# A change to a kernel

A Trainium2 kernel in raw Bass for eight cores. Each change is traced through the code before it is run; then its result is given, and at the end why.

## The inputs

From the reference program:

~~~python
kernel_name = 'mk_recurrent_d1_jaxref_2048_70be0d'
~~~

The reference program's inputs, by name, type and shape, before any split over the cores:

~~~text
L0_attn_x: float32 [4, 4096, 2048]
L0_attn_wq_down: float32 [1536, 2048]
L0_attn_wq_up: float32 [2048, 1536]
L0_attn_wq_rope: float32 [1024, 1536]
L0_attn_q_norm_w: float32 [1536]
L0_attn_wkv_down: float32 [512, 2048]
L0_attn_kv_norm_w: float32 [512]
L0_attn_wkv_up: float32 [4096, 512]
L0_attn_wk_rope: float32 [64, 2048]
L0_attn_wo: float32 [2048, 2048]
L0_ffn_gate_w: float32 [5632, 2048]
L0_ffn_up_w: float32 [5632, 2048]
L0_ffn_down_w: float32 [2048, 5632]
L0_ffn_gate_s: float32 [5632]
L0_ffn_up_s: float32 [5632]
L0_ffn_down_s: float32 [2048]
~~~

## The kernel

This version passes the check below. Parts that the changes do not touch are left out, as marked.

~~~python
import math
import numpy as np
import ml_dtypes
from contextlib import ExitStack
import concourse.bass as bass
import concourse.mybir as mybir
from concourse.bass_utils import run_bass_kernel_spmd
F32 = mybir.dt.float32
BF16 = mybir.dt.bfloat16
AF = mybir.ActivationFunctionType
ALU = mybir.AluOpType
AX = mybir.AxisListType
BF = ml_dtypes.bfloat16
B_, S, D = 4, 4096, 2048
NH, DN, DR, DV = 16, 128, 64, 128
QR, KVR, INTER = 1536, 512, 5632
NDC = D // 128
NRQ = QR // 128
NRKV = KVR // 128
NIC = INTER // 128
# ... lines 21 to 24 left out
OWN = S // 2
NB = OWN // 128
VS = 132
# ... lines 28 to 43 left out
    ev, od = list(range(0, DR, 2)), list(range(1, DR, 2))
# ... lines 45 to 71 left out
        rows = np.concatenate([own, oth])
# ... lines 73 to 89 left out
    def wait_ge(self, sem, n):
        if n > self.passed.get(sem.name, 0):
            self.e.wait_ge(sem, n)
            self.passed[sem.name] = n
class Tally:
    def __init__(self, sem, step=1):
        self.sem, self.step, self.n = sem, step, 0
    def up(self, ins):
        ins.then_inc(self.sem, self.step)
        self.n += self.step
        return self.n
def rank(keys):
    return {k: i + 1 for i, k in enumerate(keys)}
def r3(ap2d, nchunks):
    return ap2d.rearrange("p (a f) -> p a f", a=nchunks)
LAG = 6
NP, NPT = 4, 8
BORDER = [15, 0, 14, 1, 13, 2, 12, 3, 11, 4, 10, 5, 9, 6, 8, 7]
CSEQ = [0, 1, 4, 2, 5, 3, 6, 7]
ENGINES = 5
def build():
# ... lines 111 to 125 left out
    down_d = dt("downP", [4 * 128, NIC * 512], F32, ein)
    qnw_d = dt("qnw", [128, NRQ], F32, ein)
    kvnw_d = dt("kvnw", [128, NRKV], F32, ein)
    gs_d = dt("gs", [128, NIC], F32, ein)
    us_d = dt("us", [128, NIC], F32, ein)
# ... lines 131 to 136 left out
    qpscr = dt("qpscr", [8 * 128, OWN], BF16, "Internal")
    oscr = dt("oscr", [4 * 128, NH * 512], BF16, "Internal")
    qscr = dt("qscr", [NH * 128, OWN], BF16, "Internal")
    kscr = dt("kscr", [NH * 128, S], BF16, "Internal")
    vscr = dt("vscr", [NH * 128, 32 * VS], BF16, "Internal")
    hscr = dt("hscr", [2 * 128, NIC * 1024], BF16, "Internal")
    with ExitStack() as gctx:
        sbt = lambda n, sh, d: gctx.enter_context(nc.sbuf_tensor(n, sh, d))
        sem = lambda n: gctx.enter_context(nc.semaphore(n))
        sems = lambda n, k: [sem(f"{n}{i}") for i in range(k)]
        i16 = sbt("i16", [128, 128], BF16)
        i32 = sbt("i32", [128, 128], F32)
# ... lines 149 to 155 stand in the diff
        qx = right("qx", [128, NRQ * OWN], BF16)
        qraw = qx
        wctx = gctx.enter_context(ExitStack())
# ... lines 159 to 173 left out
        with ExitStack() as ctx:
            sb = lambda n, sh, d: ctx.enter_context(nc.sbuf_tensor(n, sh, d))
            ps = lambda n, sh, d: ctx.enter_context(nc.psum_tensor(n, sh, d))
# ... lines 177 to 193 left out
            rt = [sb(f"rt{i}", [64, 512], F32) for i in range(2)]
# ... lines 195 to 199 left out
            unit_in, consts_in, kvw_in, qw_in = sem("a_unit_in"), sem("a_consts_in"), sem("a_kvw_in"), sems("a_qw_in", 4)
            x_in, xt_in, cs_in = sems("a_x_in", 5), sems("a_xt_in", 4), sems("a_cs_in", 2)
            xn_out, kv_out = sems("a_xn_out", 2), sem("a_kv_out")
            job_done, sum_done = sem("a_job_done"), sem("a_sum_done")
            xn_done, sq_done, add_done = sem("a_xn_done"), sem("a_sq_done"), sem("a_add_done")
            ones_set, ln_set, t_mm = sem("a_ones_set"), sem("a_ln_set"), sem("a_t_mm")
            freed, freed_act = sem("a_freed"), sem("a_freed_act")
# ... lines 207 to 213 stand in the diff
                A = lambda n, t: ("L1", n, t)
                B = lambda n, t: ("L2", n, t)
                T = lambda n, t: ("T", n, t)
                def weave(jobs, at):
                    out, j = [], 0
                    for ev_ in jobs:
                        out.append(ev_)
                        if ev_[0] == "job":
                            out += at.get(j, [])
# ... lines 223 to 234 stand in the diff
                ev += weave(kv(0), {0: [T(1, 0)], 1: [A(1, 2), B(1, 2)], 2: [T(1, 1)], 3: [A(1, 3), B(1, 3)], 4: [T(1, 2)]})
# ... lines 236 to 244 stand in the diff
                return ev
            EV = sched()
            kinds = lambda *k: [e for e in EV if e[0] in k]
            JOB = rank([(n,) + j for _, n, j in kinds("job")])
            LASTJOB = {n: max(v for k, v in JOB.items() if k[0] == n) for n in range(8)}
            SQ = rank([(n,) + j for _, n, j in kinds("job") if j[0] != "kr"])
            ADD = rank([(n,) + j for _, n, j in kinds("job") if j[0] != "kr" and j[1] > 0])
            RING = []
            for ev_ in EV:
                if ev_[0] == "job" and ev_[2][0] != "kv":
                    RING.append((ev_[1],) + ev_[2])
                elif ev_[0] == "T":
# ... lines 257 to 263 stand in the diff
                if k < 0:
                    return
                if by_act(RING[k]):
                    g.wait_ge(freed_act, FREED[RING[k]])
                else:
                    g.wait_ge(freed, FREED[RING[k]])
# ... lines 270 to 307 left out
            def bank(n, job):
                return ps_kv[job[1]] if job[0] == "kv" else ps_mm[SLOT[(n,) + job] % 3]
            @blk.sync
            def a_sync(e):
                g = Gate(e)
# ... lines 313 to 318 stand in the diff
                    g.wait_ge(xn_done, XN[n, t])
                    place_free(g, n)
                    e.dma_start_transpose(out=r3(xt[n % 2][:], NDC)[:, :, t * 128:(t + 1) * 128],
                                          in_=xn[(n * 4 + t) % 2][:]).then_inc(xt_in[t], 16)
                for t in range(4):
                    g.wait_ge(xt_in[t], 16 * (8 - len(TURNED)))
                e.nop().then_inc(stage_done, 1)
            @blk.gpsimd
            def a_gp(e):
# ... lines 328 to 332 left out
                for z in range(4):
                    cols = slice(z * 384, (z + 1) * 384)
# ... lines 335 to 366 left out
            def a_tensor(e):
# ... lines 368 to 370 left out
                for ev_ in EV:
# ... lines 372 to 408 left out
                    elif ev_[0] == "qc":
# ... lines 410 to 412 left out
                        for tt in range(4):
                            mm = e.matmul(ps_st[:, tt:tt + 1], accq[:, tt * 128:(tt + 1) * 128], ones[:, 0:1],
                                          start=True, stop=True)
                        mm.then_inc(sum_done, 1)
                g.wait_ge(job_done, len(JOB))
                g.wait_ge(sum_done, len(SUM))
                e.nop().then_inc(stage_done, 1)
            @blk.vector
            def a_vec(e):
                g = Gate(e)
                chain = Tally(a_chain)
# ... lines 424 to 430 stand in the diff
                        tt = n * 4 + t
                        sl = tt % 2
                        g.wait_ge(x_in[XSLOT[tt]], XCOUNT[tt])
                        g.wait_ge(xn_done, XN[n, t] - 2)
                        for k in range(4):
                            st = chain.up(e.bn_stats(st6[sl][:, k * 6:(k + 1) * 6], xb[XSLOT[tt]][:, k * 512:(k + 1) * 512]))
                        e.wait_ge(a_chain, st)
# ... lines 438 to 445 left out
                    elif ev_[0] == "T":
                        _, n, t = ev_
                        place_free(g, n)
                        for j in (0, 2):
                            k = SLOT[n, "t", 4 * t + j]
                            g.wait_ge(t_mm, TMM[n, "t", 4 * t + j])
                            e.tensor_copy(r3(xt[n % 2][:], NDC)[:, 4 * j:4 * j + 4, t * 128:(t + 1) * 128],
                                          r3(ps_mm[k % 3][:], 4)).then_inc(freed, 1)
                    elif ev_[0] == "job":
# ... lines 455 to 468 stand in the diff
                            g.wait_ge(kro_set, n)
# ... lines 470 to 476 stand in the diff
                        g.wait_ge(n_root, QIDX[ev_[1]])
                        e.wait_ge(a_chain, chain.up(e.reciprocal(uq[1][:], uq[0][:])))
                        e.wait_ge(a_chain, chain.up(e.tensor_scalar(scq[:, c * 4:(c + 1) * 4], uq[1][:], SCALE, None,
                                                                    ALU.mult, ALU.bypass)))
                    elif ev_[0] == "ka":
                        n = ev_[1]
                        g.wait_ge(rb_done, KVJ[n])
                        e.wait_ge(a_chain, chain.up(e.reciprocal(rb[:], rb[:])))
# ... lines 485 to 494 left out
            def a_scalar(e):
# ... lines 496 to 508 left out
                for ev_ in EV:
# ... lines 510 to 545 left out
                    elif ev_[0] == "job":
# ... lines 547 to 549 left out
                        nm, r = job
# ... lines 551 to 554 left out
                        if r == 0:
                            dst = acck if nm == "kv" else accq
                            g.wait_ge(sum_done, (SUM["kc", n - 1] if n > 0 else 0) if nm == "kv" else PASTQ[n])
                        else:
                            dst = sq[r % 2]
                            g.wait_ge(add_done, SQP[(n,) + job])
# ... lines 561 to 566 stand in the diff
                g.wait_ge(sq_done, len(SQ))
                g.wait_ge(freed_act, N_FREED_ACT)
                g.wait_ge(rb_done, 8)
                g.wait_ge(n_root, 4)
                e.nop().then_inc(stage_done, 1)
        hd = [right("hd0", [128, S + 32 * VS + 2 * OWN], BF16), None]
        gu_w = [right("gu0", [128, 2 * D], BF16), None]
        rx = right("rx", [128, 4096], F32)
        kk, vv, qn, qp, gw, uw = ([None] * 2 for _ in range(6))
        def head_views(i):
            a, b, c = S, S + 32 * VS, S + 32 * VS + OWN
            kk[i], vv[i], qn[i], qp[i] = hd[i][:, 0:a], hd[i][:, a:b], hd[i][:, b:c], hd[i][:, c:c + OWN]
# ... lines 579 to 585 stand in the diff
            kvcn = sb("kvcn", [128, NRKV * S], BF16)
            stv = [sb(f"stv{k}", [128, 8 * VS], BF16) for k in range(4)]
# ... lines 588 to 592 left out
            qp_out = sems("r_qp_out", 2)
# ... lines 594 to 605 left out
            def landing(h, k):
# ... lines 607 to 609 left out
                return r3(stv[k - 6][:], 8)[:, :, 0:128], r3(src[:], 8)
            HALVES = [(h, k) for h in range(NH) for k in range(2)] + [(h, k) for h in range(NH) for k in range(2, NPC)]
            def load_head(e, h, part):
                rows, i = slice(h * 128, (h + 1) * 128), h % 2
                kc, vc, qc = (slice(part * w, (part + 1) * w) for w in (512, 4 * VS, 256))
# ... lines 615 to 632 stand in the diff
            def load_gu(e, i, part):
                W, src = (gw, gate_d) if part < 4 else (uw, up_d)
                cols = slice(part % 4 * 512, (part % 4 + 1) * 512)
                e.dma_start(out=W[i % 2][:, cols], in_=src[i * 128:(i + 1) * 128, cols]).then_inc(gu_in[i % 2], 16)
            @blk.sync
            def r_sync(e):
                g = Gate(e)
                xc_next = 0
                for idx, (h, k) in enumerate(HALVES):
# ... lines 642 to 649 left out
                    rows = slice(h * 128, (h + 1) * 128)
# ... lines 651 to 657 left out
                    if k == 1:
                        for z in range(2):
                            row = ((h // 4) * 2 + z) * 128
# ... lines 661 to 671 left out
                for k in range(NPC):
                    g.wait_ge(st_out[k], 16 * NH)
                e.nop().then_inc(stage_done, 1)
            @blk.gpsimd
            def r_gp(e):
                g = Gate(e)
                for h in range(NH):
# ... lines 679 to 686 stand in the diff
                    e.tensor_tensor(qst[0], rp[0], rp[1], ALU.subtract).then_inc(rot_out, 1)
                    g.wait_ge(rot_out, 2 * h + 1)
                    e.tensor_tensor(qst[1], rp[2], rp[3], ALU.add).then_inc(rot_out, 1)
                    g.wait_ge(rot_out, 2 * h + 2)
                    if 1 <= h < NH - 1:
# ... lines 692 to 696 left out
                            wupkv_in[h - 2], 16)
                for h in range(1, NH - 1):
# ... lines 699 to 711 stand in the diff
                g = Gate(e)
                g.wait_ge(freed, N_FREED)
                g.wait_ge(freed_act, N_FREED_ACT)
                g.wait_ge(sq_done, len(SQ))
                for h, k in HALVES:
                    kind, cc = PIECES[k]
                    m = number(h, k)
                    if k == 0:
                        hg, c0 = h // 4, h % 4
                        g.wait_ge(wqr_in[hg], 16)
                        g.wait_ge(rot_set, 4 * h)
                        for z in range(2):
                            for r in range(NRQ):
                                mm = e.matmul(ps_r[z][:], wqr[hg][:, r * 256 + z * 128:r * 256 + (z + 1) * 128],
# ... lines 726 to 736 left out
                    for z in range(2):
# ... lines 738 to 750 left out
                        else:
                            for u in range(4):
                                for r in range(NRKV):
                                    k0 = r * S + (c * 4 + u) * 128
                                    mm = e.matmul(bk[:, u * 128:(u + 1) * 128], kvcn[:, k0:k0 + 128],
# ... lines 756 to 762 left out
            def r_vec(e):
                g = Gate(e)
                g.wait_ge(t_mm, len(TMM))
                for t in range(4):
                    g.wait_ge(xt_in[t], 16 * (8 - len(TURNED)))
                for h, k in HALVES:
                    if (h, k) == (1, 0):
                        g.wait_ge(stage_done, ENGINES)
                        g.wait_ge(kv_out, 16 * 8)
# ... lines 772 to 777 stand in the diff
                        c = h % 4
                        cc, ss = rot_tab[c]
# ... lines 780 to 783 left out
                        e.tensor_tensor(rp[0], E[:], cc, ALU.mult).then_inc(rot_set, 1)
                        e.tensor_tensor(rp[3], E[:], ss, ALU.mult).then_inc(rot_set, 1)
# ... lines 786 to 797 left out
            def r_scalar(e):
                g = Gate(e)
                for h, k in HALVES:
# ... lines 801 to 808 left out
                    if k % 2 == 0:
# ... lines 810 to 812 left out
                        e.activation(dst, src, AF.Copy).then_inc(act_copy, 1)
                g.wait_ge(act_copy, NM // 2)
                e.nop().then_inc(stage_done, 1)
        wctx.close()
        dw = [right(f"dw{i}", [128, 4 * 512], BF16) for i in range(4)]
        dw_in = sems("d_dw_in", 4)
        def load_dw(e, q):
            blk_, pc = q // 11, q % 11
# ... lines 821 to 826 stand in the diff
            hd[1] = sb("hd1", [128, S + 32 * VS + 2 * OWN], BF16)
            gu_w[1] = sb("gu1", [128, 2 * D], BF16)
            head_views(1)
            pp = [sb(f"pp{i}", [128, 1024], BF16) for i in range(NP)]
            pt = [sb(f"pt{i}", [128, 1024], BF16) for i in range(NPT)]
            ost = [sb(f"ost{i}", [128, OWN], BF16) for i in range(2)]
            ot = [sb(f"ot{i}", [128, 512], BF16) for i in range(4)]
# ... lines 834 to 836 left out
            fac = [sb(f"fac{i}", [128, 1], F32) for i in range(8)]
            linv = [sb(f"linv{i}", [128, 1], F32) for i in range(4)]
# ... lines 839 to 858 stand in the diff
                    ns = i // 4 + 1
                    for s_ in range(ns):
                        UNITS.append((h, i, s_, ns, h * NB + oi))
            NU = len(UNITS)
            PER_H = NU // NH
            LASTU = {h: (h + 1) * PER_H - 1 for h in range(NH)}
            NGU = NIC * 4
            QUARTERS = sorted((max(BORDER.index(4 * z + j) for j in range(4)), z) for z in range(4))
            HDN = [hd[0][:, j * 4096:(j + 1) * 4096] for j in range(3)] + [gu_w[0][:]] + [
                qx[:, j * 4096:(j + 1) * 4096] for j in range(6)] + [rx.bitcast(BF16)[:, 0:4096]]
            hdn_in = sems("d_hdn_in", 11)
            def h_landed(g, t):
                for s_ in range(3):
                    g.wait_ge(h_out[s_], 16 * len(range(s_, t + 1, 3)))
            def load_hdn_whole(e, g2, j):
                e.dma_start(out=HDN[j], in_=hscr[g2 * 128:(g2 + 1) * 128, j * 4096:(j + 1) * 4096]).then_inc(hdn_in[j], 16)
            def load_hdn(e, g2, j, part):
                cols = slice(j * 4096 + part * 1024, j * 4096 + (part + 1) * 1024)
                e.dma_start(out=HDN[j][:, part * 1024:(part + 1) * 1024],
                            in_=hscr[g2 * 128:(g2 + 1) * 128, cols]).then_inc(hdn_in[j], 16)
            def width(i, s_, ns):
                return 512 if s_ < ns - 1 else 128 * (i % 4 + 1)
            def product_time(n):
                _, i, s_, ns, _ = UNITS[n]
                w = width(i, s_, ns)
                return 4 * w + 2 * (w // 128) * 129 + (256 if s_ == ns - 1 else 0)
            def steps():
# ... lines 886 to 893 stand in the diff
                        ev += [("PV", m), ("merge", m)]
                        h, _, s_, ns, row = UNITS[m]
                        if s_ == ns - 1:
# ... lines 897 to 908 stand in the diff
                        halves += 1
                return ev + [v for _, v in sorted(later, key=lambda z: z[0])]
            EVC = steps()
            EXP, FAC, n_act = {}, {}, 0
            for n in range(NU):
# ... lines 914 to 919 left out
            def b_sync(e):
                g = Gate(e)
                e.wait_ge(stage_done, 2 * ENGINES)
                for ev_ in EVC:
                    if ev_[0] == "S":
                        n = ev_[1]
                        h, i, s_, ns, _ = UNITS[n]
                        w2 = 2 * width(i, s_, ns)
                        g.wait_ge(act_done, EXP[n])
                        g.wait_ge(pv_done, n - NPT + 1)
                        e.dma_start_transpose(out=r3(pt[n % NPT][:, 0:w2], w2 // 128),
                                              in_=pp[n % NP][:, 0:w2]).then_inc(p_in[n % NPT], 16)
                    elif ev_[0] == "ot":
                        _, h, z, k = ev_
                        g.wait_ge(o_set, h * NB + QUARTERS[k][0] + 1)
                        g.wait_ge(o_out[k], 16 * h)
                        e.dma_start_transpose(out=r3(ot[k][:], 4), in_=ost[h % 2][:, z * 512:(z + 1) * 512]).then_inc(
# ... lines 937 to 950 stand in the diff
                        h, i = row // NB, BORDER[row % NB]
                        if row % NB == 0:
                            for k in range(4):
                                g.wait_ge(ot_in[k], 16 * (h - 1))
                        g.wait_ge(inv_set, row + 1)
                        g.wait_ge(o_set, row)
                        e.tensor_scalar(ost[h % 2][:, i * 128:(i + 1) * 128], oacc[row % 4][:, 0:128],
                                        linv[row % 4][:], None, ALU.mult, ALU.bypass).then_inc(o_set, 1)
                    elif ev_[0] == "load":
                        _, h, part = ev_
                        if h >= 2:
                            g.wait_ge(pv_done, LASTU[h - 2] + 1)
# ... lines 963 to 971 stand in the diff
                        e.dma_start(out=oscr[z * 128:(z + 1) * 128, h * 512:(h + 1) * 512], in_=ot[k][:]).then_inc(
                            o_out[k], 16)
                    elif ev_[0] == "U":
                        u = ev_[1]
                        i, hf = u // 4, u % 4
                        if hf % 2 == 1:
                            t = u // 2
                            g.wait_ge(h_set, u + 1)
                            e.dma_start(out=hscr[(hf // 2) * 128:(hf // 2 + 1) * 128, i * 1024:(i + 1) * 1024],
                                        in_=hst[t % 3][:]).then_inc(h_out[t % 3], 16)
                        if u >= 3:
                            i, z = (u - 3) // 4, (u - 3) % 4
                            g.wait_ge(gu_mm, 2 * (4 * i + 4))
                            if i + 2 < NIC:
                                load_gu(e, i + 2, 2 * z)
                                load_gu(e, i + 2, 2 * z + 1)
                            elif i + 2 == NIC:
                                load_hdn(e, 0, 3, z)
                        if u == NGU - 1:
                            g.wait_ge(gu_mm, 2 * NGU)
# ... lines 992 to 1002 stand in the diff
                g = Gate(e)
                g.wait_ge(act_copy, NM // 2)
                g.wait_ge(dve_copy, NM // 2)
                for ev_ in EVC:
                    if ev_[0] == "S":
                        n = ev_[1]
                        h, i, s_, ns, _ = UNITS[n]
# ... lines 1010 to 1032 stand in the diff
                        h, i, s_, ns, _ = UNITS[n]
                        w = width(i, s_, ns)
                        g.wait_ge(p_in[n % NPT], 16 * (n // NPT + 1))
# ... lines 1036 to 1038 left out
                        for j in range(2 * nt):
                            kt = (j // nt) * NB + s_ * 4 + j % nt
                            mm = e.matmul(ps_o[n % 2][:, 0:129], pt[n % NPT][:, j * 128:(j + 1) * 128],
                                          V[:, kt, 0:129], start=(j == 0), stop=(j == 2 * nt - 1))
                        mm.then_inc(pv_done, 1)
                    elif ev_[0] in ("G", "U"):
# ... lines 1045 to 1051 stand in the diff
                        else:
                            g.wait_ge(h_set, u)
                            bk, W = ps_u, uw[i % 2]
                        for dc in range(NDC):
                            mm = e.matmul(bk[:], W[:, dc * 128:(dc + 1) * 128], xc[hf][:, dc * 512:(dc + 1) * 512],
                                          start=(dc == 0), stop=(dc == NDC - 1))
                        mm.then_inc(gu_mm, 1)
                g.wait_ge(pv_done, NU)
                g.wait_ge(gu_mm, 2 * NGU)
                e.nop().then_inc(stage_done, 1)
            @blk.vector
# ... lines 1063 to 1072 stand in the diff
                        n = ev_[1]
                        h, i, s_, ns, _ = UNITS[n]
                        w = width(i, s_, ns)
                        if n >= 7:
                            g.wait_ge(act_done, FAC[n - 7])
                        e.tensor_reduce(nmx[n % 8][:], r3(ps_s[n % 2][:], 2)[:, :, 0:w], AX.XY, ALU.max,
                                        negate=True)._wait_ge(sc_done, n + 1).then_inc(max_set, 1)
# ... lines 1080 to 1086 left out
                    elif ev_[0] == "merge":
                        n = ev_[1]
                        h, i, s_, ns, row = UNITS[n]
                        A = oacc[row % 4]
# ... lines 1091 to 1101 left out
                    elif ev_[0] == "U":
# ... lines 1103 to 1110 left out
                        e.scalar_tensor_tensor(hst[t % 3][:, (u % 2) * 512:(u % 2 + 1) * 512], ps_u[:], gu[:, i:i + 1],
                                               tg[:], ALU.mult, ALU.mult)._wait_ge(gu_mm, 2 * u + 2).then_inc(h_set, 1)
                g.wait_ge(merged, NU)
                g.wait_ge(inv_set, NH * NB)
                g.wait_ge(h_set, NGU)
                e.nop().then_inc(stage_done, 1)
            @blk.scalar
# ... lines 1118 to 1125 stand in the diff
                        n = ev_[1]
                        h, i, s_, ns, _ = UNITS[n]
                        w = width(i, s_, ns)
                        if n >= NP:
                            g.wait_ge(p_in[(n - NP) % NPT], 16 * ((n - NP) // NPT + 1))
                        e.activation(r3(pp[n % NP][:, 0:2 * w], 2), r3(ps_s[n % 2][:], 2)[:, :, 0:w], AF.Exp,
                                     bias=bia[n % 8][:], scale=scq[:, i:i + 1])._wait_ge(
                                         bia_set, n + 1).then_inc(act_done, 1)
                        if s_ > 0:
                            g.wait_ge(merged, n - 7)
                            e.activation(fac[n % 8][:], bia[(n - 1) % 8][:], AF.Exp, bias=bia[n % 8][:],
                                         scale=-1.0).then_inc(act_done, 1)
# ... lines 1138 to 1145 left out
        with ExitStack() as ctx:
            sb = lambda n, sh, d: ctx.enter_context(nc.sbuf_tensor(n, sh, d))
            ps = lambda n, sh, d: ctx.enter_context(nc.psum_tensor(n, sh, d))
# ... lines 1149 to 1164 left out
            def place(k):
                b_, tt = k // 8, k % 8
                row = (b_ // 4) * 1024 + tt * 128
                return slice(row, row + 128), slice((b_ % 4) * 512, (b_ % 4 + 1) * 512)
            @blk.sync
            def c_sync(e):
                g = Gate(e)
                e.wait_ge(stage_done, 3 * ENGINES)
                for k in range(64):
                    rows, cols = place(k)
                    g.wait_ge(fin, k + 1)
                    e.dma_start(out=out_d[rows, cols], in_=yt[k % 8][:]).then_inc(out_out[k % 8], 16)
                for i in range(8):
                    e.wait_ge(out_out[i], 16 * 8)
# ... lines 1179 to 1191 stand in the diff
                    if 33 <= q - 4 < 44:
                        load_hdn_whole(e, 1, q - 4 - 33)
                    if (q - 4) % 11 in (4, 5, 6, 7):
                        load_wo((q - 4) // 11, (4, 5, 6, 7).index((q - 4) % 11))
            @blk.tensor
            def c_tensor(e):
                g = Gate(e)
                g.wait_ge(act_done, n_act)
                g.wait_ge(merged, NU)
                g.wait_ge(h_set, NGU)
                for b_ in range(8):
                    g2 = b_ // 4
# ... lines 1204 to 1210 stand in the diff
                                g.wait_ge(r_set, 8 * (b_ - 1) + tt + 1)
                            mm = e.matmul(bk[tt][:], HDN[ic // 4][:, (ic % 4) * 1024 + tt * 128:(ic % 4) * 1024 + (tt + 1) * 128],
                                          dw[q % 4][:, (ic % 4) * 512:(ic % 4 + 1) * 512],
                                          start=(ic == 0), stop=(ic == NIC - 1))
                            if ic == NIC - 1:
                                mm.then_inc(d_mm, 1)
                        if ic % 4 == 3 and ic < NIC - 1:
# ... lines 1218 to 1224 stand in the diff
                                          wo[:, hh * 512:(hh + 1) * 512], start=(hh == 0), stop=(hh == NH - 1))
                        mm.then_inc(w_mm, 1)
            @blk.vector
            def c_vec(e):
                g = Gate(e)
                e.wait_ge(stage_done, 3 * ENGINES)
                g.wait_ge(ds_in, 16)
                for b_ in range(8):
                    k0, db = 8 * b_, b_ % 4
# ... lines 1234 to 1247 left out
            def c_scalar(e):
                g = Gate(e)
                e.wait_ge(stage_done, 3 * ENGINES)
                def load_x(k):
                    rows, cols = place(k)
# ... lines 1253 to 1259 stand in the diff
                load_oc(1)
                for k in range(4):
                    load_x(k)
                for b_ in range(8):
                    k0 = 8 * b_
                    for tt in range(8):
                        g.wait_ge(y_set, k0 + tt + 1)
# ... lines 1267 to 1286 left out
~~~

## The check

Each version is built for the chip and then run in the instruction-level simulator with its race detector on. The run must end, and the outputs must be finite and agree with the reference within bounds. A version can fail by a data race, a semaphore race, a deadlock, NaN or inf, wrong values, a read of memory that it has not written, or a refusal by the build. The simulator fills memory that was never written with NaN and refuses most reads of bytes that still belong to an earlier tile. The race detector takes semaphore waits and drains, with what follows from them, as order. Queue order serves between TensorE's matmuls and transposes, except in the row-tile case below; on another engine it does not order a compute instruction's write after an earlier compute instruction's read, whatever the distance. It also counts as data races, when nothing orders them, two engines on one PSUM bank and 32-partition quadrant, reads included; two matmuls from different row tiles of one tiling mode into one bank and quadrant; and two Pool instructions in which different Q7 cores both read or both write the same 16 partitions, the cores being counted from each operand's start partition. A wait on an engine's compute instruction covers its earlier compute instructions. Most reads of SBUF or PSUM bytes last written under another tensor's name are refused, padding included.

## Change 1, to the kernel above

~~~diff
--- before.py
+++ after.py
@@ -149,7 +149,9 @@
         ones = sbt("ones", [128, 128], F32)
         mask = sbt("mask_s", [128, 256], BF16)
         scq = sbt("scq", [128, NB], F32)
-        kro = sbt("kro", [128, S], BF16)
+        kro = sbt("kro", [128, OWN], BF16)
+        gs, us, gh, gu = (sbt(n, [128, NIC], F32) for n in ("gs_s", "us_s", "gh", "gu"))
+        gs_in, gc_set = sem("gs_in"), sem("gc_set")
         stage_done = sem("stage_done")
         blk = gctx.enter_context(nc.Block())
         right = lambda n, sh, d: gctx.enter_context(nc.sbuf_tensor(n, sh, d, side="right"))
@@ -207,7 +209,7 @@
             kro_set, kv_set = sem("a_kro_set"), sem("a_kv_set")
             eps_set, var_set, ln_root, rb_done, n_root = sem("a_eps_set"), sem("a_var_set"), sem("a_ln_root"), sem("a_rb_done"), sem("a_n_root")
             a_chain = sem("a_chain")
-            TURNED = (0, 1, 3, 5, 7)
+            TURNED = tuple(range(8))
             def sched():
                 q = lambda n, *rs: [("job", n, ("q", r)) for r in rs]
                 kv = lambda n: [("job", n, ("kv", r)) for r in range(NRKV)] + [("job", n, ("kr", 0)), ("kc", n), ("ka", n)]
@@ -223,12 +225,13 @@
                             j += 1
                     return out
                 def foreign(n, m, own):
-                    return weave(kv(n), {0: [T(m, 0), B(m, 2)], 1: [T(m, 1), B(m, 3)], 2: [T(m, 2)],
+                    return weave(kv(n), {0: [T(m, 0), A(m, 2), B(m, 2)], 1: [T(m, 1), A(m, 3), B(m, 3)], 2: [T(m, 2)],
                                          3: [T(m, 3), ("qc", n - 1)], 4: [("xs", m)] if own else []})
                 def own(n):
-                    at = {3: [A(n + 1, 0)], 4: [B(n + 1, 0)], 5: [A(n + 1, 1)], 6: [B(n + 1, 1)], 7: [A(n + 1, 2)],
-                          8: [B(n + 1, 2)], 9: [A(n + 1, 3)], 10: [B(n + 1, 3)], 11: [A(n + 2, 0)], 12: [B(n + 2, 0)],
-                          13: [A(n + 2, 1)], 14: [B(n + 2, 1)], 15: [A(n + 2, 2)], 16: [A(n + 2, 3)]}
+                    at = {2: [A(n + 1, 0)], 3: [B(n + 1, 0)], 4: [A(n + 1, 1)], 5: [B(n + 1, 1), T(n + 1, 0)],
+                          6: [A(n + 1, 2)], 7: [B(n + 1, 2), T(n + 1, 1)], 8: [A(n + 1, 3)], 9: [B(n + 1, 3), T(n + 1, 2)],
+                          10: [T(n + 1, 3)], 11: [A(n + 2, 0)], 12: [B(n + 2, 0)],
+                          13: [A(n + 2, 1)], 14: [B(n + 2, 1)]}
                     return weave(q(n, *range(6)) + kv(n) + q(n, *range(6, NRQ)), at)
                 ev = [A(0, 0), B(0, 0), A(0, 1), B(0, 1), T(0, 0), A(0, 2), B(0, 2), T(0, 1), A(0, 3), B(0, 3), T(0, 2),
                       T(0, 3), A(1, 0), B(1, 0), A(1, 1), B(1, 1)]
@@ -236,9 +239,8 @@
                 ev += weave(q(0, 0, 1, 2), {0: [("xs", 0)], 1: [T(1, 3)]})
                 ev += kv(1)
                 ev += weave(q(0, *range(3, NRQ)), {1: [("xs", 1)], 3: [A(2, 0)], 4: [B(2, 0)], 6: [A(2, 1)], 7: [B(2, 1)]})
-                ev += weave(q(1, *range(NRQ)), {0: [A(2, 2)], 1: [("qc", 0), B(2, 2)], 2: [A(2, 3)], 3: [B(2, 3)],
-                                                5: [A(3, 0)], 6: [B(3, 0)], 8: [A(3, 1)], 9: [B(3, 1)], 10: [A(3, 2)],
-                                                11: [A(3, 3)]})
+                ev += weave(q(1, *range(NRQ)), {0: [T(2, 0), A(2, 2)], 1: [("qc", 0), B(2, 2)], 2: [T(2, 1), A(2, 3)], 3: [B(2, 3)],
+                                                4: [T(2, 2)], 5: [A(3, 0), T(2, 3)], 6: [B(3, 0)], 8: [A(3, 1)], 9: [B(3, 1)]})
                 ev += foreign(2, 3, True) + own(3) + foreign(4, 5, True) + own(5) + foreign(6, 7, False)
                 last = kv(7)
                 ev += [last[4]] + last[:4] + last[5:]
@@ -257,7 +259,7 @@
                     RING += [(ev_[1], "t", 4 * ev_[2] + j) for j in range(4)]
             SLOT = {k: i for i, k in enumerate(RING)}
             TMM = rank([k for k in RING if k[1] == "t"])
-            by_act = lambda key: key[1] == "t" and key[2] % 2 == 1
+            by_act = lambda key: key[1] == "q" or key[1] == "t" and key[2] % 2 == 1
             FREED = {**rank([k for k in RING if not by_act(k)]), **rank([k for k in RING if by_act(k)])}
             N_FREED, N_FREED_ACT = len([k for k in RING if not by_act(k)]), len([k for k in RING if by_act(k)])
             def slot_free(g, k):
@@ -313,6 +315,8 @@
                 e.dma_start(out=i16[:], in_=i16_d).then_inc(unit_in, 16)
                 for out_, in_ in ((mask, mask_d), (qnw, qnw_d), (kvnw, kvnw_d), (i32, i32_d)):
                     e.dma_start(out=out_[:], in_=in_).then_inc(consts_in, 16)
+                for out_, in_ in ((gs, gs_d), (us, us_d)):
+                    e.dma_start(out=out_[:], in_=in_).then_inc(gs_in, 16)
                 for _, n, t in kinds("L2"):
                     if n in TURNED:
                         continue
@@ -424,7 +428,6 @@
                 e.memset(ones[:], 1.0).then_inc(ones_set, 1)
                 e.memset(eps[:, 0:1], EPS_LN).then_inc(eps_set, 1)
                 e.memset(eps[:, 1:2], EPS_RMS).then_inc(eps_set, 1)
-                e.wait_ge(a_chain, chain.up(e.memset(kro[64:128, :], 0.0)))
                 for ev_ in EV:
                     if ev_[0] == "L1":
                         _, n, t = ev_
@@ -455,14 +458,7 @@
                         _, n, job = ev_
                         c = CSEQ[n]
                         bk = bank(n, job)
-                        if job[0] == "q":
-                            r = job[1]
-                            g.wait_ge(xn_done, 8)
-                            g.wait_ge(consts_in, 64)
-                            g.wait_ge(sq_done, SQ[(n,) + job])
-                            e.tensor_scalar(qraw[:, r * OWN + c * 512:r * OWN + (c + 1) * 512], bk[:],
-                                            qnw[:, r:r + 1], None, ALU.mult, ALU.bypass).then_inc(freed, 1)
-                        elif job[0] == "kr":
+                        if job[0] == "kr":
                             w_ = cs[n % 2]
                             g.wait_ge(job_done, JOB[(n,) + job])
                             g.wait_ge(cs_in[n % 2], 16 * (n // 2 + 1))
@@ -470,7 +466,8 @@
                             e.tensor_tensor(rt[0][:], bk[0:64, :], w_[0:64, :], ALU.mult)
                             e.tensor_tensor(rt[1][:], bk[64:128, :], w_[64:128, :], ALU.mult).then_inc(freed, 1)
                             e.wait_ge(freed, FREED[(n,) + job])
-                            e.tensor_tensor(kro[0:64, c * 512:(c + 1) * 512], rt[0][:], rt[1][:],
+                            z, c0 = c // 4, c % 4
+                            e.tensor_tensor(kro[z * 64:(z + 1) * 64, c0 * 512:(c0 + 1) * 512], rt[0][:], rt[1][:],
                                             ALU.add).then_inc(kro_set, 1)
                     elif ev_[0] == "qc":
                         c = CSEQ[ev_[1]]
@@ -561,6 +558,12 @@
                         g.wait_ge(job_done, JOB[(n,) + job])
                         e.activation(dst[:], bank(n, job)[:], AF.Square,
                                      scale=1.0 / math.sqrt(KVR) if nm == "kv" else 1.0).then_inc(sq_done, 1)
+                        if nm == "q":
+                            c = CSEQ[n]
+                            g.wait_ge(xn_done, 8)
+                            g.wait_ge(consts_in, 64)
+                            e.activation(qraw[:, r * OWN + c * 512:r * OWN + (c + 1) * 512], bank(n, job)[:], AF.Copy,
+                                         scale=qnw[:, r:r + 1]).then_inc(freed_act, 1)
                 g.wait_ge(cs_in[0], 16 * 4)
                 g.wait_ge(cs_in[1], 16 * 4)
                 g.wait_ge(xn_done, 32)
@@ -579,7 +582,7 @@
             gw[i], uw[i] = gu_w[i][:, 0:D], gu_w[i][:, D:2 * D]
         head_views(0)
         xc = [qx[:, i * 8192:(i + 1) * 8192] for i in range(3)] + [rx.bitcast(BF16)[:]]
-        pads_set, hd_in, gu_in, xc_in = sem("pads_set"), sems("hd_in", 2), sems("gu_in", 2), sems("xc_in", 4)
+        hd_in, gu_in, xc_in = sems("hd_in", 2), sems("gu_in", 2), sems("xc_in", 4)
         with ExitStack() as ctx:
             sb = lambda n, sh, d: ctx.enter_context(nc.sbuf_tensor(n, sh, d))
             ps = lambda n, sh, d: ctx.enter_context(nc.psum_tensor(n, sh, d))
@@ -615,18 +618,12 @@
                 e.dma_start(out=kk[i][:, kc], in_=kscr[rows, kc]).then_inc(hd_in[i], 16)
                 e.dma_start(out=vv[i][:, vc], in_=vscr[rows, vc]).then_inc(hd_in[i], 16)
                 e.dma_start(out=qn[i][:, qc], in_=qscr[rows, qc]).then_inc(hd_in[i], 16)
-                if part < 2:
-                    row = ((h // 4) * 2 + part) * 128 + 32 * (h % 4)
+                if part < 4:
+                    row = ((h // 4) * 2 + part % 2) * 128 + 32 * (h % 4)
                     e.dma_start(out=qp[i][part * 32:(part + 1) * 32, :], in_=qpscr[row:row + 32, :]).then_inc(hd_in[i], 16)
-            def load_head_0(e):
-                e.dma_start(out=qn[0], in_=qscr[0:128, :]).then_inc(hd_in[0], 16)
-                for z in range(2):
-                    e.dma_start(out=qp[0][z * 32:(z + 1) * 32, :], in_=qpscr[z * 128:z * 128 + 32, :]).then_inc(hd_in[0], 16)
-                e.dma_start(out=kk[0], in_=kscr[0:128, :]).then_inc(hd_in[0], 16)
-                e.dma_start(out=vv[0], in_=vscr[0:128, :]).then_inc(hd_in[0], 16)
-            PARTS_H, WHOLE_H, PARTS_G, WHOLE_G = 16 * (3 * 8 + 2), 16 * 5, 16 * 8, 16 * 2
+            PARTS_H, PARTS_G, WHOLE_G = 16 * (3 * 8 + 4), 16 * 8, 16 * 2
             def head_count(h):
-                return PARTS_H * (h // 2) + (WHOLE_H if h % 2 == 0 else PARTS_H)
+                return PARTS_H * (h // 2 + 1)
             def load_gu_whole(e, i):
                 e.dma_start(out=gw[i], in_=gate_d[i * 128:(i + 1) * 128, :]).then_inc(gu_in[i], 16)
                 e.dma_start(out=uw[i], in_=up_d[i * 128:(i + 1) * 128, :]).then_inc(gu_in[i], 16)
@@ -679,8 +676,6 @@
                     if h == 1:
                         g.wait_ge(stage_done, ENGINES)
                         g.wait_ge(kv_out, 16 * 8)
-                        e.memset(qp[0][64:128, :], 0.0).then_inc(pads_set, 1)
-                        g.wait_ge(pads_set, 1)
                     for z in range(2):
                         g.wait_ge(qp_out[z], 16 * h)
                     g.wait_ge(rot_set, 4 * h + 4)
@@ -699,13 +694,13 @@
                     g.wait_ge(piece_mm, NQ + 8 * h)
                     e.dma_start(out=wupkv[(h + 1) % 2], in_=wup_d[(h + 1) * 128:(h + 2) * 128, 0:1024]).then_inc(
                         wupkv_in[(h + 1) % 2], 16)
-                    if h == 8:
+                    if 3 <= h < 11:
                         for k in range(NPC):
                             g.wait_ge(st_out[k], 16)
                         for z in range(2):
                             g.wait_ge(qp_out[z], 16 * 4)
-                        load_head_0(e)
-                        load_gu_whole(e, 0)
+                        load_head(e, 0, h - 3)
+                        load_gu(e, 0, h - 3)
                 e.nop().then_inc(stage_done, 1)
             @blk.tensor
             def r_tensor(e):
@@ -772,6 +767,10 @@
                         for z in range(4):
                             e.memset(stv[z][:], 1.0).then_inc(ones_v, 1)
                         g.wait_ge(ones_v, 4)
+                        g.wait_ge(gs_in, 32)
+                        e.tensor_scalar(gh[:], gs[:], 0.5, None, ALU.mult, ALU.bypass).then_inc(gc_set, 1)
+                        g.wait_ge(gc_set, 1)
+                        e.tensor_tensor(gu[:], gh[:], us[:], ALU.mult).then_inc(gc_set, 1)
                     if (h, k) == (0, 2):
                         g.wait_ge(rot_set, 4 * NH)
                     if k == 0:
@@ -821,6 +820,10 @@
             db = blk_ % 4
             e.dma_start(out=dw[q % 4][:], in_=down_d[db * 128:(db + 1) * 128, pc * 2048:(pc + 1) * 2048]).then_inc(
                 dw_in[q % 4], 16)
+        def load_dw_part(e, q, z):
+            cols = slice(z * 512, (z + 1) * 512)
+            e.dma_start(out=dw[q][:, cols], in_=down_d[0:128, q * 2048 + z * 512:q * 2048 + (z + 1) * 512]).then_inc(
+                dw_in[q], 16)
         with ExitStack() as ctx:
             sb = lambda n, sh, d: ctx.enter_context(nc.sbuf_tensor(n, sh, d))
             ps = lambda n, sh, d: ctx.enter_context(nc.psum_tensor(n, sh, d))
@@ -839,20 +842,16 @@
             th = [sb(f"th{i}", [128, 512], F32) for i in range(2)]
             tg = sb("tg", [128, 512], F32)
             hst = [sb(f"hst{i}", [128, 1024], BF16) for i in range(3)]
-            gs = sb("gs_s", [128, NIC], F32)
-            us = sb("us_s", [128, NIC], F32)
-            gh = sb("gh", [128, NIC], F32)
-            gu = sb("gu", [128, NIC], F32)
             ps_s = [ps(f"ps_s{i}", [128, 1024], F32) for i in range(2)]
             ps_o = [ps(f"ps_o{i}", [128, 512], F32) for i in range(2)]
             ps_g = ps("ps_g", [128, 512], F32)
             ps_u = ps("ps_u", [128, 512], F32)
-            p_in, gs_in = sems("b_p_in", NPT), sem("b_gs_in")
+            p_in = sems("b_p_in", NPT)
             ot_in, o_out, h_out = sems("b_ot_in", 4), sems("b_o_out", 4), sems("b_h_out", 3)
             sc_done, pv_done, act_done = sem("b_sc_done"), sem("b_pv_done"), sem("b_act_done")
             max_set, bia_set, merged, inv_set = sem("b_max_set"), sem("b_bia_set"), sem("b_merged"), sem("b_inv_set")
             o_set = sem("b_o_set")
-            gu_mm, th_set, tg_set, h_set, gc_set = sem("b_gu_mm"), sem("b_th_set"), sem("b_tg_set"), sem("b_h_set"), sem("b_gc_set")
+            gu_mm, th_set, tg_set, h_set = sem("b_gu_mm"), sem("b_th_set"), sem("b_tg_set"), sem("b_h_set")
             UNITS = []
             for h in range(NH):
                 for oi, i in enumerate(BORDER):
@@ -886,8 +885,9 @@
                 total = sum(product_time(n) for n in range(NU))
                 ev, done, halves, later = [("G", 0), ("U", 0)], 0, 2, []
                 for n in range(NU + LAG):
+                    if n < NU and n % 2 == 0:
+                        ev += [("S", n), ("S", n + 1)]
                     if n < NU:
-                        ev.append(("S", n))
                         done += product_time(n)
                     if n >= LAG:
                         m = n - LAG
@@ -897,12 +897,14 @@
                             ev.append(("norm", row))
                             for k, (place_, z) in enumerate(QUARTERS):
                                 if place_ == row % NB:
-                                    later += [(n + 3, ("ot", h, z, k)), (n + 6, ("store", h, z, k))]
+                                    later += [(n + 3, ("ot", h, z, k)), (n + 9, ("store", h, z, k))]
                     ev += [v for at, v in later if at == n]
                     later = [(at, v) for at, v in later if at != n]
                     h, at = n // PER_H, n % PER_H - LAG - 2
-                    if 1 <= h + 1 <= NH and n < NU and at >= 0 and at % 3 == 0 and at // 3 < (8 if h + 1 < NH else 3):
+                    if 1 <= h + 1 <= NH and n < NU and h + 1 < NH and at >= 0 and at % 3 == 0 and at // 3 < 8:
                         ev.append(("load", h + 1, at // 3))
+                    if h + 1 == NH and n < NU and at >= 0 and at % 2 == 0 and at // 2 < 12:
+                        ev.append(("load", NH, at // 2))
                     due = 2 + (2 * NGU - 2) * done // total if n < NU - 1 else 2 * NGU - (NU + LAG - 1 - n)
                     while halves < due:
                         ev.append(("G" if halves % 2 == 0 else "U", halves // 2))
@@ -937,14 +939,14 @@
                             ot_in[k], 16)
                 for k in range(4):
                     g.wait_ge(ot_in[k], 16 * NH)
+                    g.wait_ge(o_out[k], 16 * NH)
+                h_landed(g, NGU // 2 - 1)
                 e.nop().then_inc(stage_done, 1)
             @blk.gpsimd
             def b_gp(e):
                 g = Gate(e)
                 e.wait_ge(stage_done, 2 * ENGINES)
                 load_gu_whole(e, 1)
-                e.memset(qp[1][64:128, :], 0.0).then_inc(pads_set, 1)
-                g.wait_ge(pads_set, 2)
                 for ev_ in EVC:
                     if ev_[0] == "norm":
                         row = ev_[1]
@@ -963,9 +965,8 @@
                         if h < NH:
                             load_head(e, h, part)
                         else:
-                            h_landed(g, 2 * (4 * part + 3))
-                            for z in range(4):
-                                load_hdn(e, 0, part, z)
+                            h_landed(g, 2 * (4 * (part // 4) + 3))
+                            load_hdn(e, 0, part // 4, part % 4)
                     elif ev_[0] == "store":
                         _, h, z, k = ev_
                         g.wait_ge(ot_in[k], 16 * (h + 1))
@@ -992,11 +993,9 @@
                             for j in range(4, 11):
                                 h_landed(g, 2 * (4 * j + 3))
                                 load_hdn_whole(e, 0, j)
-                        if u % 4 == 1 and NIC - 6 <= u // 4 < NIC - 2:
-                            load_dw(e, u // 4 - (NIC - 6))
-                for k in range(4):
-                    g.wait_ge(o_out[k], 16 * NH)
-                h_landed(g, NGU // 2 - 1)
+                        k = u - (NGU - 40)
+                        if 0 <= k < 32 and k % 2 == 0:
+                            load_dw_part(e, k // 8, k // 2 % 4)
                 e.nop().then_inc(stage_done, 1)
             @blk.tensor
             def b_tensor(e):
@@ -1010,23 +1009,48 @@
                         w = width(i, s_, ns)
                         if n % PER_H == 0:
                             g.wait_ge(hd_in[h % 2], head_count(h))
-                            g.wait_ge(pads_set, min(h, 1) + 1)
-                        if n >= 2:
-                            g.wait_ge(act_done, EXP[n - 2])
-                        P = r3(ps_s[n % 2][:], 2)
-                        diag = s_ == ns - 1
-                        qs = slice(i * 128, (i + 1) * 128)
-                        ks = [slice(z * OWN + s_ * 512, z * OWN + s_ * 512 + w) for z in range(2)]
-                        for z in range(2):
-                            e.matmul(P[:, z, 0:w], qn[h % 2][:, qs], kk[h % 2][:, ks[z]],
-                                     start=True, stop=False, skip_group_check=True)
-                        for z in range(2):
-                            mm = e.matmul(P[:, z, 0:w], qp[h % 2][:, qs], kro[:, ks[z]],
-                                          start=False, stop=not diag, skip_group_check=True)
-                        if diag:
+                        if n % 2 == 1:
+                            continue
+                        pair = [(m,) + UNITS[m][:4] for m in (n, n + 1)]
+                        def plain(m, h, i, s_, ns, first):
+                            w = width(i, s_, ns)
+                            P = r3(ps_s[m % 2][:], 2)
+                            diag = s_ == ns - 1
+                            for z in range(2):
+                                k0 = z * OWN + s_ * 512
+                                mm = e.matmul(P[:, z, 0:w], qn[h % 2][:, i * 128:(i + 1) * 128], kk[h % 2][:, k0:k0 + w],
+                                              start=first, stop=not first and not diag, skip_group_check=True)
+                            return mm
+                        def rotated(m, h, i, s_, ns, first):
+                            w = width(i, s_, ns)
+                            P = r3(ps_s[m % 2][:], 2)
+                            for z in range(2):
+                                rows = slice(z * 64, (z + 1) * 64)
+                                mm = e.matmul(P[:, z, 0:w], qp[h % 2][rows, i * 128:(i + 1) * 128],
+                                              kro[rows, s_ * 512:s_ * 512 + w], start=first,
+                                              stop=not first and s_ < ns - 1, skip_group_check=True)
+                            return mm
+                        def masked(m, h, i, s_, ns):
+                            w = width(i, s_, ns)
+                            P = r3(ps_s[m % 2][:], 2)
                             for z in range(2):
                                 mm = e.matmul(P[:, z, w - 128:w], i16[:], mask[:, z * 128:(z + 1) * 128],
                                               start=False, stop=True, skip_group_check=True)
+                            return mm
+                        if n >= 2:
+                            g.wait_ge(act_done, EXP[n - 2])
+                        plain(*pair[0], True)
+                        if n >= 2:
+                            g.wait_ge(act_done, EXP[n - 1])
+                        mm = rotated(*pair[0], False)
+                        if s_ < ns - 1:
+                            mm.then_inc(sc_done, 1)
+                        rotated(*pair[1], True)
+                        if s_ == ns - 1:
+                            masked(*pair[0]).then_inc(sc_done, 1)
+                        mm = plain(*pair[1], False)
+                        if pair[1][3] == pair[1][4] - 1:
+                            mm = masked(*pair[1])
                         mm.then_inc(sc_done, 1)
                     elif ev_[0] == "PV":
                         n = ev_[1]
@@ -1045,7 +1069,7 @@
                         u = ev_[1]
                         i, hf = u // 4, u % 4
                         if ev_[0] == "G":
-                            g.wait_ge(gu_in[i % 2], WHOLE_G + PARTS_G * (i // 2))
+                            g.wait_ge(gu_in[i % 2], PARTS_G * (i // 2 + 1) if i % 2 == 0 else WHOLE_G + PARTS_G * (i // 2))
                             g.wait_ge(xc_in[hf], 16 * 8)
                             g.wait_ge(tg_set, u)
                             bk, W = ps_g, gw[i % 2]
@@ -1063,10 +1087,6 @@
             def b_vec(e):
                 g = Gate(e)
                 e.wait_ge(stage_done, 2 * ENGINES)
-                g.wait_ge(gs_in, 32)
-                e.tensor_scalar(gh[:], gs[:], 0.5, None, ALU.mult, ALU.bypass).then_inc(gc_set, 1)
-                g.wait_ge(gc_set, 1)
-                e.tensor_tensor(gu[:], gh[:], us[:], ALU.mult).then_inc(gc_set, 1)
                 g.wait_ge(gc_set, 2)
                 for ev_ in EVC:
                     if ev_[0] == "S":
@@ -1118,8 +1138,6 @@
             def b_scalar(e):
                 g = Gate(e)
                 e.wait_ge(stage_done, 2 * ENGINES)
-                for out_, in_ in ((gs, gs_d), (us, us_d)):
-                    e.dma_start(out=out_[:], in_=in_).then_inc(gs_in, 16)
                 g.wait_ge(gc_set, 2)
                 for ev_ in EVC:
                     if ev_[0] == "S":
@@ -1179,13 +1197,14 @@
             @blk.gpsimd
             def c_gp(e):
                 g = Gate(e)
-                e.wait_ge(stage_done, 3 * ENGINES)
                 def load_wo(b_, z):
                     db = b_ % 4
                     g.wait_ge(w_mm, 8 * b_)
                     e.dma_start(out=wo[:, z * 2048:(z + 1) * 2048],
                                 in_=wo_d[db * 128:(db + 1) * 128, z * 2048:(z + 1) * 2048]).then_inc(wo_in, 16)
                 for q in range(4, 89):
+                    if q == 8:
+                        g.wait_ge(stage_done, 3 * ENGINES)
                     used(g, q - 4)
                     if q < 88:
                         load_dw(e, q)
@@ -1204,7 +1223,7 @@
                     for ic in range(NIC):
                         q = b_ * 11 + ic // 4
                         if ic % 4 == 0:
-                            g.wait_ge(dw_in[q % 4], 16 * (q // 4 + 1))
+                            g.wait_ge(dw_in[q % 4], 64 + 16 * (q // 4))
                             g.wait_ge(hdn_in[ic // 4], (64 if ic < 16 else 16) + 16 * g2)
                         for tt in range(8):
                             if ic == 0:
@@ -1218,7 +1237,7 @@
                             mm.then_inc(dw_used, 1)
                     g.wait_ge(wo_in, 64 * (b_ + 1))
                     for tt in range(8):
-                        g.wait_ge(oc_in[tt // 4], 16 * (g2 + 1))
+                        g.wait_ge(oc_in[tt // 4], 64 * (g2 + 1))
                         g.wait_ge(y_set, 8 * b_ + tt + 1)
                         for hh in range(NH):
                             mm = e.matmul(bk[tt][:], oc[tt // 4][:, hh * 512 + (tt % 4) * 128:hh * 512 + (tt % 4 + 1) * 128],
@@ -1253,7 +1272,9 @@
                     g.wait_ge(fin, k - 3)
                     e.dma_start(out=xo[k % 4][:], in_=xk_d[rows, cols]).then_inc(xo_in[k % 4], 16)
                 def load_oc(gq):
-                    e.dma_start(out=oc[gq % 2][:], in_=oscr[gq * 128:(gq + 1) * 128, :]).then_inc(oc_in[gq % 2], 16)
+                    for z in range(4):
+                        cols = slice(z * 2048, (z + 1) * 2048)
+                        e.dma_start(out=oc[gq % 2][:, cols], in_=oscr[gq * 128:(gq + 1) * 128, cols]).then_inc(oc_in[gq % 2], 16)
                 g.wait_ge(hdn_in[10], 16)
                 e.dma_start(out=ds[:], in_=ds_d).then_inc(ds_in, 16)
                 load_oc(0)
~~~

### Trace

1. The hunks in order.
- Globals: `kro` becomes [128, 2048]; `gs, us, gh, gu, gs_in, gc_set` move to kernel scope.
- `TURNED` covers all eight blocks; `sched` moves L1/L2/T events.
- `by_act` takes in "q" banks; ACT evacuates them by a Copy with scale `qnw`, and the DVE branch goes.
- Sync loads gs/us in stage A. The `kro` memset and `pads_set` go.
- `kr` writes `kro` in two partition halves.
- `load_head` duplicates qp; head 0 and gate/up 0 arrive in parts at `3 <= h < 11`.
- gh/gu are computed in `r_vec`; `load_dw_part` is added.
- Scores are issued in pairs, with K=64 rotated matmuls.
- Loads for `NH` come in 12 parts; the store moves to n+9.
- The o_out and h_out waits move to sync. `c_gp` takes its stage wait at q==8.
- `dw_in`, `oc_in` and `gu_in` counts change.

2. Space. `kro` loses 4096 bytes per partition; four [128, 44] F32 tensors add 704, and they leave stage B. The total falls.

3. Gate constants. Two DMAs give `gs_in` 32; `r_vec` waits 32, writes gh, waits `gc_set` 1, then writes gu. `b_vec` and `b_scalar` wait 2. Each byte is written under its own name before use.

4. Is every L1, L2 and T event still present, and in an order that two `xn` slots allow? In q(1): T(2,0) follows job 0, B(2,2) job 1, T(2,1) job 2, B(2,3) job 3, T(2,2) job 4, T(2,3) job 5, B(3,0) job 6, B(3,1) job 9. So T(2,0) precedes B(2,2), T(2,1) precedes B(2,3), and T(2,2) precedes B(3,0). `foreign(2,3)` has T(3,0) then B(3,2), T(3,1) then B(3,3). `own(3)` has B(4,1), T(4,0), then B(4,2), T(4,1), B(4,3), T(4,2), T(4,3), then B(5,0) and B(5,1). The last `foreign(6,7)` completes block 7. No overwriting B precedes the T that needs its slot. `A` waits `XN - 2`, and in each list the L2 two places earlier stands before it.

5. Does `place_free` block a T? T(2) fills xt[0] while q(1) runs, after all jobs of block 0; T(4) runs in own(3), after kv(2); T(6) in own(5), after kv(4). PE has issued those jobs earlier in EV. `xt_in` waits become `16 * (8 - 8)` = 0, and no DMA writes `xt` any more. The consumer waits for `xt` lie in omitted lines.

6. Ring banks. T gives j=0,2 to DVE and j=1,3 to ACT; q now increments `freed_act`, and kr stays on `freed`. Each engine walks EV, so its increments come in RING order and agree with `FREED`. Could PE overwrite a q bank after Square but before Copy? `slot_free` waits `freed_act`, which is attached to the later Copy, so it cannot.

7. The Copy itself: bank in PSUM, `scale=qnw[:, r:r+1]` fp32 [128,1], bf16 output in SBUF. The Trainium skill's ScalarE page allows scale as a per-partition pointer, which covers this operand. `xn_done` 8 and `consts_in` 64 moved along with it. `r_tensor` waits `freed_act` N_FREED_ACT before reading `qraw`. That also covers ACT's writes.

8. `kro`. For n=0, c=0 writes rows 0-63, columns 0-511; n=2, c=4 writes rows 64-127, columns 0-511; n=7, c=7 writes rows 64-127, columns 1536-2047. CSEQ covers 0..7, so all bytes are written and the memset is not needed. Both inputs, rt[0] and rt[1], start at partition 0; only the output starts at 64, a quadrant boundary. `freed` orders the products ahead of the sum.

9. `qp`: parts 0..3 write rows 0-31 (z0), 32-63 (z1), 64-95 (z0), 96-127 (z1). So both halves hold the same 64 rotated dims, matching `kro`. The count is 3*8+4 = 28 DMAs, 448; `head_count(h)` is 448*(h//2+1). Head 0 gets eight parts at h=3..10.

10. Can head 0 at h=3 be read too early from DRAM? `st_out[k]` 16 and `qp_out` 64 are waited; qpscr group 0 is four column stores, so 64 covers it. Stage A is closed by the `stage_done` wait at h==1, which protects hd[0] and gu_w[0]. The staging reuse that keeps a second `st_out[k]` store out lies partly in omitted lines; the wait value is unaltered.

11. `gu_in[0]`: eight parts give 128, and i=2 waits 256: `PARTS_G*(i//2+1)`. For odd i, 32 plus 128 per reload. Both match.

12. The pair on PE, n=0: plain(0) writes banks z=0,1 of ps_s0; rotated(0) adds; rotated(1) starts ps_s1; masked(0) only when diagonal; then plain(1). For n=2, `EXP[0]` precedes ps_s0 and `EXP[1]` precedes ps_s1. For n=638 the waits are EXP[636] and EXP[637]. PER_H is 4*(1+2+3+4) = 40, even, so no pair spans two heads.

13. Do row tiles collide? Rotated z=0 uses rows 0-63 and z=1 rows 64-127. ps_s is 1024 fp32, two banks, and z picks the bank. Row tile 0 therefore only writes even banks and row tile 64 odd ones. Plain and masked use the full 128 rows, a different tiling mode, sharing rows with either half. The skill's TensorE page says MATMULs start and complete in program order, so the last instruction's `sc_done` stands for the earlier tile too.

14. Accumulation: in pair[1] the starting matmul is rotated, over the same w columns and four quadrants as plain. Start clears that bank's bits once; plain and masked then add. Diagonal pair[0] is signalled from masked, otherwise from rotated. One increment per unit, in order.

15. Does S(n+1) ahead of PV(n-6) deadlock? At S(n+1) sync needs `pv_done` n-6, and PV up to n-7 has been issued, exactly n-6 increments. ACT's `merged` n-6 is likewise satisfied by merge n-7. DVE needs FAC[n-6], from an earlier S. No cycle.

16. ot at n+3, store at n+9: the last ot of a head lands at 40h+8, and the first norm of the next at 40h+9. Each ot[k] recurs 40 units later, after its store. In the tail, sorting keeps ot before store.

17. Part loads for NH: offsets 8, 10 .. 30 give 12, i.e. HDN 0..2 by four quarters. `LASTU[14]+1` protects hd[0]; `h_landed` protects hscr. `hdn_in` reaches 64.

18. Down weights: k=0,2..30 gives four dw tiles with four parts, 64 each; PE waits 64, then 80 at q=4. `c_gp` at q=4..7 touches only dw after `used`; wo starts at q=8, just after the stage wait. `load_oc` gives 64 per load; PE waits 64*(g2+1). Sync's final `o_out` and `h_landed` waits precede its `stage_done`, so the oscr and hscr reads are covered.

19. Forecast: no fault appears in the printed lines. The riskiest new access is the half-row matmul on `kro`/`qp`; it is closed by `P[:, z, 0:w]`, which gives each row tile its own bank, with four-part `qp` loads filling both halves. Residual doubt lies in omitted waits on `xt`. The version is expected to pass.

Verdict before the run: it passes the check (chance of passing: 80 in 100).

### Result

The version deadlocked.

~~~text
DeadlockException: Deadlock detected!
simulate(): machine quiescent with 5 timeline(s) still parked — deadlock:
  Core 0: PE waits for ACT, ACT waits for PE.
  Core 0: PE is stuck at I-883 (EventSemaphore, just before kernel.py:384): a_freed_act (Sem143) is 28 and must be >= 29. ACT I-3362 (Activation, kernel.py:565) would add 1, but comes 3 instructions after I-3359, where ACT is stuck; 83 more instructions would add to it.
  Core 0: ACT is stuck at I-3359 (EventSemaphore, just before kernel.py:559): a_sum_done (Sem135) is 2 and must be >= 3. PE I-915 (Matmult, kernel.py:418) would add 1, but comes 32 instructions after I-883, where PE is stuck; 9 more instructions would add to it.
  Core 0: DVE is stuck at I-2715 (EventSemaphore, just before kernel.py:455): a_t_mm (Sem141) is 34 and must be >= 35. PE I-887 (Matmult, kernel.py:384) would add 1, but comes 4 instructions after I-883, where PE is stuck; 93 more instructions would add to it.
  Core 0: SP is stuck at I-3837 (EventSemaphore, just before kernel.py:654): r_act_copy (Sem177) is 0 and must be >= 1. ACT I-8794 (Activation, kernel.py:812) would add 1, but comes 478 instructions after I-3359, where ACT is stuck; 79 more instructions would add to it.
  Core 0: PL is stuck at I-125 (EventSemaphore, just before kernel.py:355): a_sq_done (Sem137) is 20 and must be >= 22. ACT I-3361 (Activation, kernel.py:559) would add 1, but comes 2 instructions after I-3359, where ACT is stuck; 59 more instructions would add to it.
~~~

## Trying a fix

PE and ACT wait on each other over one event order. Blocks 0 and 1 give `freed_act` 16 from odd transposes, and block 0's q jobs give 12: 28. The 29th is the Copy of job (1, q, 0). In the new `q(1)` weave, T(2, 0) follows that job, and its third bank, (2, t, 2), lies three ring places later, so PE waits for that Copy. ACT stands before the job's Square: `accq` may be overwritten only after `sum_done` 3, likely `PASTQ[1]`, which is ("qc", 0) behind kc 0 and kc 1. PE issues it only after T(2, 0) and job 1. `t_mm` 34 is 32 plus two. The insertion of T(2, 0) at 0 is the fault; the old DVE evacuation also needed `sq_done`. T(2, 0) must follow ("qc", 0) yet precede B(2, 2). Moving T leaves the sum at its former place. The other printed `qc` events precede the next q jobs.

~~~diff
--- before.py
+++ after.py
@@ -240,5 +240,5 @@
                 ev += kv(1)
                 ev += weave(q(0, *range(3, NRQ)), {1: [("xs", 1)], 3: [A(2, 0)], 4: [B(2, 0)], 6: [A(2, 1)], 7: [B(2, 1)]})
-                ev += weave(q(1, *range(NRQ)), {0: [T(2, 0), A(2, 2)], 1: [("qc", 0), B(2, 2)], 2: [T(2, 1), A(2, 3)], 3: [B(2, 3)],
+                ev += weave(q(1, *range(NRQ)), {0: [A(2, 2)], 1: [("qc", 0), T(2, 0), B(2, 2)], 2: [T(2, 1), A(2, 3)], 3: [B(2, 3)],
                                                 4: [T(2, 2)], 5: [A(3, 0), T(2, 3)], 6: [B(3, 0)], 8: [A(3, 1)], 9: [B(3, 1)]})
                 ev += foreign(2, 3, True) + own(3) + foreign(4, 5, True) + own(5) + foreign(6, 7, False)
~~~

Between job (1, q, 0) and ("qc", 0) PE now has only job (1, q, 1), whose bank hangs on an earlier ring entry. The sum reaches 3, ACT frees bank 29, and T(2, 0) proceeds, still ahead of B(2, 2). The total counts and space stay as they were, since the same events remain, and the ranks are derived from `EV`. The remaining risk is a later fault that the deadlock hid: left-out `xt` waits, the paired scores or the part loads. Chance of passing: 77 in 100.

The patched version passed the check.

The pass confirms that the wait cycle is gone and that it hid nothing else that this check reports; the patched version was not run on a chip. It cures the fault by order alone, placing `T(2, 0)` one job later. No run tested the other hunks alone. The try likely read `PASTQ`, a left-out line, rightly. "T(2, 0) must follow" is too strong: `T(2, 0)` ahead of job (1, q, 0) would break this cycle too.

## Why change 1 failed

The rule that decides the case comes from the code. A bank of `ps_mm` comes back three ring entries later, and only after the engine that empties it has freed it; for a q bank that is now ACT, with the Copy after its Square. For a q job with `r == 0` ACT first waits for the previous q block's sum, because `accq` is both the Square's destination and the operand of that sum. So between a block's first q job and the sum of the block before, PE may issue at most two more ring entries.

Before the change block 2 was turned by DMA, and only q1 stood between them. DVE's evacuation of q banks also waited for the Square, so the new `by_act` did not create the cycle.

The Trainium skill's hang page lists unsatisfiable semaphore waits as a cause, so a chip would be expected to hang too (not run).

The trace in hindsight. Step 6 was true as an answer to its own question, but too narrow: "`slot_free` waits `freed_act`, which is attached to the later Copy, so it cannot." It tested only whether a bank could be overwritten too early, and assumed that ACT could always reach that Copy. ACT's `g.wait_ge(sum_done, ...)` with `PASTQ[n]`, ahead of the first Square of a q block, was never followed.

Step 4 recited `T(2,0)` after job 0 but left `("qc", 0)` after job 1 out of its list. Step 5 asked about blocking only for `place_free`, never for the three-bank ring.

The printed code was enough to raise the question: `accq` appears both as the Square's destination and in the qc matmuls, and `T` puts four entries into three banks. Step 19's "no fault appears" fell with that. The patched version keeps the moved transposes, so their order against this one sum was what the trace had to check.

To carry over. When a schedule change puts bank-consuming events between a job and the event its evacuating engine waits for, count the ring slots between them and check that the producer can reach that event before it needs the job's bank back.
